# A change to a kernel

A Trainium2 kernel in raw Bass. Each change is traced through the code before it is run; then its result is given, and at the end why.

## The inputs

From the reference program:

~~~python
kernel_name = 'mk_prb_d2_jaxref_r8_d3ea71'
~~~

The reference program's inputs, by name, type and shape:

~~~text
L0_attn_x: float32 [8, 512, 128]
L0_attn_Wqkv: float32 [384, 128]
L0_attn_bqkv: float32 [384]
L0_attn_Wout: float32 [128, 128]
L0_attn_bout: float32 [128]
L0_attn_gamma: float32 [128]
L0_attn_beta: float32 [128]
L0_ffn_gate_w: float32 [8, 128]
L0_ffn_gate_up_w: float32 [8, 1024, 128]
L0_ffn_down_w: float32 [8, 128, 512]
L1_attn_Wz: float32 [2, 128, 128]
L1_attn_bz: float32 [2, 128]
L1_attn_Wh: float32 [2, 128, 128]
L1_attn_bh: float32 [2, 128]
L1_ffn_Wp: float32 [128, 128]
L1_ffn_sim_matrix: float32 [8, 128]
L1_ffn_temperature: float32 []
L1_ffn_W1: float32 [8, 128, 512]
L1_ffn_b1: float32 [8, 512]
L1_ffn_W2: float32 [8, 512, 128]
L1_ffn_b2: float32 [8, 128]
~~~

## The kernel

This version passes the check below. Parts that the changes do not touch are left out, as marked.

~~~python
import concourse.bass as bass
from concourse import mybir
from concourse.alu_op_type import AluOpType as ALU
from contextlib import ExitStack
P = 128
B, S, D = 8, 512, 128
NT = B * S // P
TPS = S // P
H, HE = 16, 8
E, F = 8, 512
FC = F // P
NBLK = 2 * NT + E
ROW = D + 2
TAG, WGT = D, D + 1
FEAT_EPS = 1e-4
LN_EPS = 1e-5
NORM_EPS = 1e-12
LOADS = 4
TPL = NT // LOADS
NXG, NYB = 6, 4
BIG = 3.0e38
class Chain:
    def __init__(self, engine, sem):
        self.engine, self.sem, self.n = engine, sem, 0
    def add(self, ins):
        ins.then_inc(self.sem, 1)
        self.n += 1
    def wait(self):
        self.engine.wait_ge(self.sem, self.n)
    def link(self, ins):
        self.add(ins)
        self.wait()
def after(engine, sem, n):
    if n > 0:
        engine.wait_ge(sem, n)
def build(nc, x_d, wqkv_d, bqkv_d, wout_d, bout_d, gamma_d, beta_d, gatew_d, gu_d, dw_d,
          wz_d, bz_d, wh_d, bh_d, wp_d, sim_d, temp_d, w1_d, b1_d, w2_d, b2_d, list0_d, list1_d, res_d, out_d):
    fp32, bf16 = mybir.dt.float32, mybir.dt.bfloat16
    i32, u32 = mybir.dt.int32, mybir.dt.uint32
    ACT = mybir.ActivationFunctionType
    AX = mybir.AxisListType
    ctx = ExitStack()
    with ctx:
        def sb(name, shape, dt=fp32):
            return ctx.enter_context(nc.sbuf_tensor(name, shape, dt))
        def sem(name):
            return ctx.enter_context(nc.semaphore(name))
        def sems(name, n=2):
            return [sem(f"{name}{k}") for k in range(n)]
# ... lines 50 to 56 left out
        big = sb("big", [P, 3 * NT * D])
# ... lines 58 to 61 left out
        scr = sb("scr", [P, 6144])
        qTb = sb("qTb", [P, 2 * S])
        tmp = sb("tmp", [P, 2048])
        ident = sb("ident", [P, P])
        ones = sb("ones", [P, NT * E])
        tri = sb("tri", [P, P])
        smask = sb("smask", [P, P + H])
        nostate = sb("nostate", [P, P + H])
        upper16 = sb("upper16", [P, P], bf16)
        ones16 = sb("ones16", [P, P], bf16)
        rev = sb("rev", [P, E])
# ... lines 73 to 87 left out
        sim = sb("sim", [E, D])
        simn = sb("simn", [E, 4])
        simT = sb("simT", [P, E])
        state = sb("state", [P, 2 * (P + H)])
        st = sb("st", [P, NT * 6])
        sto = sb("sto", [P, NBLK * E])
        ln = sb("ln", [P, 8 * NT])
        lg = sb("lg", [P, NT * E])
# ... lines 96 to 103 left out
        bex = [sb(f"bex{l}", [1, NBLK], i32) for l in range(2)]
        def part(a, at, size, n):
            return [a[:, at + k * size:at + (k + 1) * size] for k in range(n)]
        rt = part(tmp, 0, NT * E, 8)
        ex = part(scr, 0, S, 2)
        kvx = part(scr, 0, 1024, 2)
        pr = part(scr, 2048, 1024, 2)
        red = scr[:, 4096:4608]
        att = scr[:, 4608:5120]
        kq = scr[:, 5120:5632]
        aT = scr[:, 5632:6144]
        dred, sden, rden = part(lg, 0, TPS * H, 3)
        qT = part(qTb, 0, S, 2)
        stt = part(state, 0, P + H, 2)
        fa = part(scr, 0, F, 2)
        fh = part(scr, 1024, F, 2)
        hT = part(scr, 2048, F, 2)
# ... lines 121 to 125 left out
        def col(a, k):
            return a.rearrange("p (t r) -> p t r", r=ROW)[:, :, k]
        NG = gu.shape[1] // ROW
        FILL = [(gu[:, 0:NG * ROW], 0, NG), (dw[:, 0:(NBLK - NG) * ROW], NG, NBLK - NG)]
        ps = ctx.enter_context(nc.psum_tensor("ps", [P, 8 * 512], fp32))
        bank = part(ps, 0, 512, 8)
# ... lines 132 to 141 left out
        gap_ready, gap_exp, picks_ready = sem("gap_ready"), sem("gap_exp"), sem("picks_ready")
        weights_ready = sem("weights_ready")
        ranks_psum, dest_ready = sem("ranks_psum"), sem("dest_ready")
        norms_ready, sim_sq, sim_root = sem("norms_ready"), sem("sim_sq"), sem("sim_root")
        listed = sems("listed", 4)
        simn_ready, simT_psum, simT_ready = sem("simn_ready"), sem("simT_psum"), sem("simT_ready")
        qkv_psum, qkv_biased, feat_exp, feat_ready = sem("qkv_psum"), sem("qkv_biased"), sem("feat_exp"), sem("feat_ready")
        kvx_ready, tri_psum, prod_ready = sem("kvx_ready"), sem("tri_psum"), sem("prod_ready")
        kq_ready, state_psum, state_ready = sem("kq_ready"), sem("state_psum"), sem("state_ready")
        inter_psum, sums_ready, att_ready = sem("inter_psum"), sem("sums_ready"), sem("att_ready")
        qT_psum, qT_ready, aT_psum, aT_ready = sem("qT_psum"), sem("qT_ready"), sem("aT_psum"), sem("aT_ready")
        o_psum, o_ready = sem("o_psum"), sem("o_ready")
# ... lines 154 to 166 left out
        SMALL = [(wqkv, wqkv_d), (wout, wout_d), (gatew, gatew_d), (wz, wz_d), (wh, wh_d), (wp, wp_d),
                 (boutr, bout_d), (bzh[:, 0:2], bz_d), (bzh[:, 2:4], bh_d), (sim, sim_d)]
        BCAST = [(bqkvb, bqkv_d), (gammab, gamma_d), (betab, beta_d), (tempb, temp_d), (b2b, b2_d)]
        NSMALL = 16 * (len(SMALL) + len(BCAST))
# ... lines 171 to 173 left out
        lists = [list0_d, list1_d]
        def group(a, k, n=TPL):
            return a[:, k * n * D:(k + 1) * n * D].rearrange("p (t d) -> p t d", d=D)
        order = [(0, 0), (0, 1)]
        for g in range(B):
            order.append((1, g))
            if g + 2 < B:
                order.append((0, g + 2))
        @block.sync
        def _(sp):
            for k in range(LOADS):
                sp.dma_start(group(x, k), x_rows[:, k * TPL:(k + 1) * TPL, :]).then_inc(x_in[k], 16)
            sp.wait_ge(fill_ready, len(FILL))
            for l in range(2):
# ... lines 188 to 194 left out
            def load_blocks(l):
                for k in range(2):
                    sp.wait_ge(listed[2 * l + k], 16 * NT)
                for b in range(NBLK):
# ... lines 199 to 202 left out
                    if l == 0 and 8 <= b < 8 + E:
                        e = b - 8
                        for to, src in ((w1, w1_d), (w2, w2_d)):
                            sp.dma_start(to[:, e * F:(e + 1) * F], src[:, e * F:(e + 1) * F]).then_inc(w2_in, 16)
                        sp.dma_start(b1b[:, e * F:(e + 1) * F], b1_d[e * F:(e + 1) * F].partition_broadcast(P))\
                            .then_inc(w2_in, 16)
            def load_results(l):
                n = (l + 1) * NBLK
                for s in range(NYB):
                    sp.wait_ge(y_out[s], 16 * n // NYB)
                if l == 0:
                    sp.wait_ge(y_psum, n)
                else:
                    sp.wait_ge(x_added, LOADS)
                for k in range(LOADS):
                    for p in range(2):
                        sp.dma_start(group(y[p], k), res_rows[:, p * NT + k * TPL:p * NT + (k + 1) * TPL, :])\
                            .then_inc(y_in[l][k], 16)
# ... lines 221 to 226 left out
            for k in range(LOADS):
                sp.wait_ge(out_ready, k + 1)
                sp.dma_start(out_rows[:, k * TPL:(k + 1) * TPL, :], group(x, k)).then_inc(stored, 16)
            sp.wait_ge(stored, 16 * LOADS)
        @block.gpsimd
        def _(pool):
            c = Chain(pool, pool_step)
            for src, c0, n in FILL:
                c.link(pool.memset(src, 0.0))
                pool.iota(col(src.bitcast(i32), TAG), [[1, n]], base=2 * NT * P + c0, channel_multiplier=NBLK)\
                    .then_inc(fill_ready, 1)
            for to, v in ((ident, 0.0), (ones, 1.0), (tri, 1.0), (smask, 1.0), (upper16, 1.0), (ones16, 1.0),
                          (nostate, 0.0)):
                c.add(pool.memset(to[:], v))
            c.wait()
            def select(t, pattern, base, mult, op, value):
                c.add(pool.affine_select(out=t, in_=t, compare_op=op, fill=value, base=base, pattern=pattern,
                                         channel_multiplier=mult))
# ... lines 245 to 249 left out
            for v, w in ((blocks, HE), (heads, 1)):
                select(v, [[-HE, H], [0, w]], 0, 1, ALU.is_ge, 0.0)
            c.wait()
            for v, w in ((blocks, HE), (heads, 1)):
                select(v, [[HE, H], [0, w]], HE - 1, -1, ALU.is_ge, 0.0)
            c.add(pool.iota(blk_start[:], [[P, NBLK]], base=0, channel_multiplier=0,
                            allow_small_or_imprecise_dtypes=True))
            c.add(pool.iota(rev[:], [[-1, E]], base=E, channel_multiplier=0, allow_small_or_imprecise_dtypes=True))
            c.wait()
            pool.memset(r9[:, 0:1], 0.0).then_inc(consts_ready, 1)
            def tag(l, k):
                if 2 * l + k:
                    pool.wait_ge(listed[2 * l + k - 1], 16 * NT)
                c.link(pool.iota(col(xn[:].bitcast(i32), TAG), [[P, NT]], base=k * NT * P, channel_multiplier=1))
                if k == 0:
                    pool.wait_ge(weights_ready, l + 1)
                c.link(pool.tensor_copy(col(xn[:], WGT), wgt[k][:]))
            def scatter(l):
                tag(l, 0)
                pool.wait_ge(dest_ready, l + 1)
                pool.wait_ge(xn_dve, (l + 1) * NT // 2)
                pool.wait_ge(xn_act, (l + 1) * NT // 2)
                pool.wait_ge(list_filled[l], 16 * len(FILL))
                for k in range(2):
                    if k:
                        tag(l, 1)
                    for t in range(NT):
                        pool.indirect_dma_start(lists[l], bass.IndirectOffsetOnAxis(ap=dst[l][k][:, t:t + 1], axis=0),
                                                xn[:, t * ROW:(t + 1) * ROW], None).then_inc(listed[2 * l + k], 16)
            def put_result(n):
                pool.wait_ge(y_ready, n + 1)
                pool.indirect_dma_start(res_d, bass.IndirectOffsetOnAxis(ap=xg[n % NXG][:, TAG:TAG + 1].bitcast(u32), axis=0),
                                        yb[n % NYB], None).then_inc(y_out[n % NYB], 16)
            scatter(0)
            beta4 = betab[:].unsqueeze(1).to_broadcast([P, TPS, D])
            gamma4 = gammab[:].unsqueeze(1).to_broadcast([P, TPS, D])
            for g in range(B):
                c.add(pool.tensor_tensor(out=group(x, g, TPS), in0=group(x, g, TPS), in1=beta4, op=ALU.add))
            c.wait()
            for n in range(NBLK):
                put_result(n)
                if n % 8 == 7 and n // 8 < B:
                    g = n // 8
                    pool.wait_ge(o_normed, (g + 1) * TPS)
                    o = group(attn_o, g, TPS)
                    c.link(pool.tensor_tensor(out=o, in0=o, in1=gamma4, op=ALU.mult))
# ... lines 296 to 301 left out
        def _(pe):
            mm, xpose = nc.tensor.matmul, nc.tensor.transpose
            pe.wait_ge(consts_ready, 1)
            pe.wait_ge(small_in, NSMALL)
            def cols(j, n=P):
                return slice(j * n, (j + 1) * n)
            def to_channels(l):
                for g in range(B + 1):
                    if g < B:
# ... lines 311 to 314 left out
                        for j in range(TPS):
                            t = g * TPS + j
                            ins = xpose(bank[g % 2][:, cols(j)], xn[:, t * ROW:t * ROW + D], ident[:])
                        ins.then_inc(xT_psum, 1)
                    if g > 0:
                        yield g - 1
            for g in to_channels(0):
                pe.wait_ge(xT_ready, g + 1)
                for j in range(TPS):
                    t = g * TPS + j
                    ins = mm(bank[4][:, cols(t, E)], xnT[:, cols(t)], gatew[:], start=True, stop=True)
                ins.then_inc(scored, 1)
            def ranks(l):
                pe.wait_ge(picks_ready, l + 1)
                mm(bank[5][:, 0:256], upper16[:], m16[:], start=True, stop=True)
                mm(bank[5][:, 256:512], ones16[:], m16[:], start=True, stop=True).then_inc(ranks_psum, 1)
            PAIRS = (0, 2, 6)
            for u in range(NT // 2):
# ... lines 333 to 335 left out
                for k in range(2):
                    t = 2 * u + k
                    ins = mm(bank[PAIRS[u % 3] + k][:, 0:3 * D], xnT[:, cols(t)], wqkv[:], start=True, stop=True)
                ins.then_inc(qkv_psum, 1)
            def qkv(t, k):
                return big[:, (3 * t + k) * D:(3 * t + k + 1) * D]
            def running(t):
                j, pair = t % TPS, 2 * (t % 2)
                pe.wait_ge(kvx_ready, t + 1)
                after(pe, prod_ready, t - 1)
                mm(bank[pair], tri[:], kvx[t % 2][:, 0:512], start=True, stop=True)
                mm(bank[pair + 1], tri[:], kvx[t % 2][:, 512:1024], start=True, stop=True)
                if j == 0:
                    after(pe, kq_ready, t // TPS)
                mm(bank[6][:, cols(j)], tri[:], qkv(t, 1), start=True, stop=True).then_inc(tri_psum, 1)
            def across(t):
                g, j = t // TPS, t % TPS
                before = stt[(t - 1) % 2] if j else nostate[:]
                after(pe, state_ready, g * (TPS - 1) + j)
                lhs = qT[g % 2][:, cols(j)]
                mm(bank[7][:, cols(j)], lhs, before[:, 0:P], start=True, stop=True)
                ins = mm(bank[5][:, 256 + j * H:256 + (j + 1) * H], lhs, before[:, P:P + H], start=True, stop=True,
                         skip_group_check=True)
                if j == TPS - 1:
                    ins.then_inc(inter_psum, 1)
                else:
                    mm(bank[5][:, 0:P], qkv(t, 1), qkv(t, 2), start=True, stop=True, skip_group_check=True)
                    mm(bank[5][:, P:P + H], qkv(t, 1), ones[:, 0:H], start=True, stop=True,
                       skip_group_check=True).then_inc(state_psum, 1)
            def project(g):
                pe.wait_ge(att_ready, g + 1)
                pe.wait_ge(qT_ready, g + 1)
                for j in range(TPS):
                    ins = xpose(bank[4][:, cols(j)], att[:, cols(j)], ident[:])
                ins.then_inc(aT_psum, 1)
                pe.wait_ge(aT_ready, g + 1)
                for j in range(TPS):
                    mm(bank[4][:, cols(j)], ones[0:1, 0:P], boutr[:], start=True, stop=False)
                    ins = mm(bank[4][:, cols(j)], aT[:, cols(j)], wout[:], start=False, stop=True)
                ins.then_inc(o_psum, 1)
            for g in range(B):
                t = g * TPS
                running(t)
                running(t + 1)
                if g:
                    project(g - 1)
                    pe.wait_ge(o_ready, g)
                if g == 0:
                    pe.wait_ge(dest_ready, 1)
                for j in range(TPS):
                    ins = xpose(bank[4][:, cols(j)], qkv(t + j, 0), ident[:])
                ins.then_inc(qT_psum, 1)
                pe.wait_ge(qT_ready, g + 1)
                after(pe, sums_ready, g)
                across(t)
                running(t + 2)
                across(t + 1)
                running(t + 3)
                across(t + 2)
                across(t + 3)
            project(B - 1)
            def ffn(l):
                wa, wb, wid = (gu, dw[:], 2 * F) if l == 0 else (w1, w2, F)
                first = l * NBLK
                def load_xpose(n):
                    pe.wait_ge(xg_in[n % NXG], 16 * (n // NXG + 1))
                    after(pe, xgT_ready, n)
                    xpose(bank[6][:, cols(n % 2)], xg[n % NXG][:, 0:D], ident[:]).then_inc(xgT_psum, 1)
                def expert(n):
                    return pe.value_load(bex[l][0:1, n - first:n - first + 1], min_val=0, max_val=E - 1)
                def up(n, e):
                    pe.wait_ge(xgT_ready, n + 1)
                    after(pe, pre_ready if l else act_ready, n - first - 1)
                    mm(bank[n % 2], xgT[n % 2], wa[:, bass.ds(e * wid, F)], start=True, stop=True).then_inc(gate_psum, 1)
                    if l == 0:
                        after(pe, h_ready, n - 1)
                        mm(bank[2 + n % 2], xgT[n % 2], wa[:, bass.ds(e * wid + F, F)], start=True, stop=True)\
                            .then_inc(up_psum, 1)
                def down(n, e):
                    pe.wait_ge(hT_ready, n + 1)
                    after(pe, y_ready, n)
                    for fc in range(FC):
                        ins = mm(bank[7][:, cols(n % 2)], hT[n % 2][:, cols(fc)],
                                 wb[:, bass.ds(e * FC * D + fc * D, D)], start=(fc == 0), stop=(fc == FC - 1))
                    ins.then_inc(y_psum, 1)
                def xpose_h(n):
                    pe.wait_ge(h_ready, n + 1)
                    after(pe, hT_ready, n)
                    for fc in range(FC):
                        ins = xpose(bank[5][:, cols(fc)], fh[n % 2][:, cols(fc)], ident[:])
                    ins.then_inc(hT_psum, 1)
                load_xpose(first)
                e = {}
                for b in range(NBLK + 2):
                    n = first + b
                    if b + 1 < NBLK:
                        load_xpose(n + 1)
                    if b < NBLK:
                        e[b] = expert(n)
                        up(n, e[b])
                    if b >= 2:
                        down(n - 2, e.pop(b - 2))
                    if 1 <= b <= NBLK:
                        xpose_h(n - 1)
# ... lines 440 to 446 left out
            def scores(g):
                pe.wait_ge(proj_ready, g + 1)
                for j in range(TPS):
                    t = g * TPS + j
                    mm(bank[4][:, cols(t, E)], projT[g % 2][:, cols(j)], simT[:], start=True, stop=True)
                    ins = mm(bank[6][:, t:t + 1], sq[g % 2][:, cols(j)], ones[:, 0:1], start=True, stop=True)
                ins.then_inc(scored, 1)
# ... lines 454 to 460 left out
            def gru(l, g):
                n = 2 * g + l if g else l
                s = l
                after(pe, gru_scan, order.index((l, g - 1)) + 1 if g else 0)
                if l:
                    pe.wait_ge(gru_scan, order.index((0, g)) + 1)
                rhs = xnT[:, cols(g, S)] if l == 0 else gh1[g % 2]
                mm(bank[2 * s], wz[:, cols(l)], rhs, start=True, stop=True)
                mm(bank[2 * s + 1], wh[:, cols(l)], rhs, start=True, stop=True).then_inc(gru_psum, 1)
            def gru_out(g):
                pe.wait_ge(gru_scan, order.index((1, g)) + 1)
                after(pe, gruT_added, g)
                for j in range(TPS):
                    ins = xpose(bank[7][:, cols(j)], gh2[g % 2][:, cols(j)], ident[:])
                ins.then_inc(gruT_psum, 1)
# ... lines 476 to 494 left out
            def normalise(l, t):
                fn(xn[:, t * ROW:t * ROW + D], x[:, t * D:(t + 1) * D], ACT.Identity, bias=ln[:, 2 * NT + t:2 * NT + t + 1],
                   scale=ln[:, NT + t:NT + t + 1]).then_inc(xn_act, 1)
# ... lines 498 to 506 left out
                def normalise_group(k):
                    act.wait_ge(rstd_ready, (LOADS + 1) * l + k + 1)
                    for t in range(k * TPL + 1, (k + 1) * TPL, 2):
                        normalise(l, t)
# ... lines 511 to 522 left out
            def gap_exps(l):
                act.wait_ge(gap_ready, l + 1)
                fn(rs[5][:], rs[4][:], ACT.Exp).then_inc(gap_exp, 1)
# ... lines 526 to 533 left out
            def project(g):
                act.wait_ge(aT_psum, g + 1)
                fn(aT, bank[4], ACT.Copy).then_inc(aT_ready, 1)
                act.wait_ge(o_psum, g + 1)
                fn(attn_o[:, g * S:(g + 1) * S], bank[4], ACT.Copy).then_inc(o_ready, 1)
# ... lines 539 to 548 left out
            def ffn(l):
                first = l * NBLK
                def evict_x(n):
                    act.wait_ge(xgT_psum, n + 1)
                    if l:
                        after(act, gate_psum, n - 1)
                    else:
                        after(act, up_psum, n - 1)
                    fn(xgT[n % 2], bank[6][:, (n % 2) * P:(n % 2 + 1) * P], ACT.Copy).then_inc(xgT_ready, 1)
                evict_x(first)
                for b in range(NBLK):
                    n = first + b
                    if b + 1 < NBLK:
                        evict_x(n + 1)
                    if l == 0:
                        act.wait_ge(gate_psum, n + 1)
                        after(act, h_ready, n - 1)
                        fn(fa[n % 2], bank[n % 2], ACT.Gelu).then_inc(act_ready, 1)
                        if b % 2 and b // 2 < NT:
                            t0 = b // 2
                            if t0 == 0:
                                act.wait_ge(rstd_ready, LOADS + 1)
                            fn(attn_o[:, t0 * D:(t0 + 1) * D], attn_o[:, t0 * D:(t0 + 1) * D], ACT.Identity,
                               bias=ln[:, 2 * NT + t0:2 * NT + t0 + 1], scale=ln[:, NT + t0:NT + t0 + 1]).then_inc(o_normed, 1)
                    else:
                        act.wait_ge(pre_ready, b + 1)
                        after(act, hT_psum, n - 1)
                        fn(fh[n % 2], fa[n % 2], ACT.Gelu).then_inc(h_ready, 1)
# ... lines 577 to 591 left out
        def _(dve):
            v = nc.vector
            c = Chain(dve, dve_step)
            def three(a, n=E):
                return a.rearrange("p (t e) -> p t e", e=n)
            def variances(stats, k0, k1):
                st6 = stats[:, k0 * 6:k1 * 6].rearrange("p (t k) -> p t k", k=6)
                mean, var, a, b2, m2 = (ln[:, k * NT + k0:k * NT + k1] for k in (0, 3, 5, 6, 7))
                c.add(v.tensor_tensor(out=a, in0=st6[:, :, 1], in1=st6[:, :, 4], op=ALU.add))
                c.add(v.tensor_tensor(out=b2, in0=st6[:, :, 1], in1=st6[:, :, 4], op=ALU.subtract))
                c.link(v.tensor_tensor(out=m2, in0=st6[:, :, 2], in1=st6[:, :, 5], op=ALU.add))
                c.add(v.tensor_scalar(mean, a, 0.5, None, ALU.mult))
                c.link(v.tensor_tensor(out=b2, in0=b2, in1=b2, op=ALU.mult))
                c.link(v.scalar_tensor_tensor(out=m2, in0=b2, scalar=D / 4.0, in1=m2, op0=ALU.mult, op1=ALU.add))
                v.tensor_scalar(var, m2, 1.0 / D, LN_EPS, ALU.mult, ALU.add).then_inc(var_ready, 1)
            def inverse_root(r, root, value, t):
                c.link(v.reciprocal(r, root))
                c.link(v.tensor_tensor(out=t, in0=r, in1=r, op=ALU.mult))
                c.link(v.tensor_tensor(out=t, in0=t, in1=value, op=ALU.mult))
                c.link(v.tensor_scalar(t, t, -0.5, 1.5, ALU.mult, ALU.add))
                c.link(v.tensor_tensor(out=r, in0=r, in1=t, op=ALU.mult))
            def rstds(k0, k1):
                mean, rstd, shift, var, root, t = (ln[:, k * NT + k0:k * NT + k1] for k in (0, 1, 2, 3, 4, 5))
                inverse_root(rstd, root, var, t)
                v.scalar_tensor_tensor(out=shift, in0=mean, scalar=-1.0, in1=rstd, op0=ALU.mult, op1=ALU.mult)\
                    .then_inc(rstd_ready, 1)
            def normalise(l):
                for k in range(LOADS):
                    dve.wait_ge(sqrt_ready, (LOADS + 1) * l + k + 1)
                    rstds(k * TPL, (k + 1) * TPL)
                    dve.wait_ge(rstd_ready, (LOADS + 1) * l + k + 1)
                    for t in range(k * TPL, (k + 1) * TPL, 2):
                        v.tensor_scalar(xn[:, t * ROW:t * ROW + D], x[:, t * D:(t + 1) * D], ln[:, t:t + 1],
                                        ln[:, NT + t:NT + t + 1], ALU.subtract, ALU.mult).then_inc(xn_dve, 1)
            def route(l):
                eq_, cand, oh1, L2, oh2, tot, scan, dest = rt
                def per_tile(a):
                    return a[:].unsqueeze(2).to_broadcast([P, NT, E])
# ... lines 630 to 673 left out
            for k in range(LOADS):
                dve.wait_ge(x_in[k], 16)
                for t in range(k * TPL, (k + 1) * TPL):
                    c.add(v.bn_stats(st[:, t * 6:(t + 1) * 6], x[:, t * D:(t + 1) * D]))
                c.wait()
                variances(st, k * TPL, (k + 1) * TPL)
            normalise(0)
# ... lines 681 to 685 left out
            def bias(u):
                dve.wait_ge(qkv_psum, u + 1)
                pair = (0, 2, 6)[u % 3]
                v.tensor_tensor(out=big[:, 2 * u * 3 * D:(2 * u + 2) * 3 * D].rearrange("p (t c) -> p t c", t=2),
                                in0=ps[:, pair * 512:(pair + 2) * 512].rearrange("p (t c) -> p t c", t=2)[:, :, 0:3 * D],
                                in1=bqkvb[:].unsqueeze(1).to_broadcast([P, 2, 3 * D]), op=ALU.add).then_inc(qkv_biased, 1)
            bias(0)
            for u in range(NT // 2):
# ... lines 694 to 698 left out
                v.scalar_tensor_tensor(out=qk, in0=ex[u % 2].rearrange("p (t c) -> p t c", t=2), scalar=1.0, in1=qk,
                                       op0=ALU.min, op1=ALU.add).then_inc(feat_ready, 1)
            dve.wait_ge(feat_ready, NT // 2)
            def heads(a, n=HE):
                return a.rearrange("p (h c) -> p h c", c=n)
            def outer(t):
                k_, v_ = (big[:, (3 * t + i) * D:(3 * t + i + 1) * D] for i in (1, 2))
                after(dve, tri_psum, t - 1)
                v.tensor_tensor(out=kvx[t % 2].rearrange("p (h f e) -> p h f e", h=H, f=HE),
                                in0=heads(v_).unsqueeze(3).to_broadcast([P, H, HE, HE]),
                                in1=heads(k_).unsqueeze(2).to_broadcast([P, H, HE, HE]), op=ALU.mult).then_inc(kvx_ready, 1)
            def query(t):
                j, pair = t % TPS, 2 * (t % 2)
                q_ = big[:, 3 * t * D:(3 * t + 1) * D]
                dve.wait_ge(tri_psum, t + 1)
                v.tensor_tensor(out=pr[t % 2].rearrange("p (h f e) -> p h f e", h=H, f=HE),
                                in0=ps[:, pair * 512:(pair + 2) * 512].rearrange("p (h f e) -> p h f e", h=H, f=HE),
                                in1=heads(q_).unsqueeze(2).to_broadcast([P, H, HE, HE]), op=ALU.mult).then_inc(prod_ready, 1)
                dve.wait_ge(prod_ready, t + 1)
                c.add(v.tensor_reduce(out=red[:, j * D:(j + 1) * D], in_=heads(pr[t % 2]), axis=AX.X, op=ALU.add))
            def mask(t):
                g, j = t // TPS, t % TPS
                dve.wait_ge(state_psum, g * (TPS - 1) + j + 1)
                if j == 0:
                    v.tensor_tensor(out=stt[t % 2], in0=bank[5][:, 0:P + H], in1=smask[:], op=ALU.mult)\
                        .then_inc(state_ready, 1)
                else:
                    c.link(v.tensor_tensor(out=stt[t % 2], in0=bank[5][:, 0:P + H], in1=smask[:], op=ALU.mult))
                    v.tensor_tensor(out=stt[t % 2], in0=stt[t % 2], in1=stt[(t - 1) % 2], op=ALU.add)\
                        .then_inc(state_ready, 1)
            def divide(g):
                dve.wait_ge(inter_psum, g + 1)
                c.add(v.tensor_tensor(out=red, in0=red, in1=bank[7], op=ALU.add))
                v.tensor_tensor(out=sden, in0=dred, in1=bank[5][:, 256:256 + TPS * H], op=ALU.add).then_inc(sums_ready, 1)
                dve.wait_ge(sums_ready, g + 1)
                c.link(v.tensor_scalar(sden, sden, FEAT_EPS * HE ** 0.5, None, ALU.add))
                c.link(v.reciprocal(rden, sden))
                after(dve, aT_psum, g)
                v.tensor_tensor(out=heads(att), in0=heads(red), in1=rden.unsqueeze(2).to_broadcast([P, TPS * H, HE]),
                                op=ALU.mult).then_inc(att_ready, 1)
            def stats(g):
                dve.wait_ge(o_ready, g + 1)
                for t in range(g * TPS, (g + 1) * TPS):
                    c.add(v.bn_stats(sto[:, t * 6:(t + 1) * 6], attn_o[:, t * D:(t + 1) * D]))
            for g in range(B):
                t = g * TPS
                outer(t)
                outer(t + 1)
                if g:
                    divide(g - 1)
                query(t)
                outer(t + 2)
                mask(t)
                query(t + 1)
                outer(t + 3)
                mask(t + 1)
                if g:
                    stats(g - 1)
                query(t + 2)
                mask(t + 2)
                query(t + 3)
                qs = big[:, 3 * t * D:3 * (t + TPS) * D].rearrange("p (t c) -> p t c", t=TPS)[:, :, 0:D]
                v.tensor_tensor(out=kq.rearrange("p (t c) -> p t c", t=TPS), in0=bank[6].rearrange("p (t c) -> p t c", t=TPS),
                                in1=qs, op=ALU.mult).then_inc(kq_ready, 1)
                dve.wait_ge(kq_ready, g + 1)
                c.link(v.tensor_reduce(out=dred, in_=heads(kq), axis=AX.X, op=ALU.add))
            divide(B - 1)
            c.add(v.tensor_scalar(bzh2[:, 0:2], bzh[:, 0:2], -1.0, None, ALU.mult))
            c.add(v.tensor_scalar(bzh2[:, 2:4], bzh[:, 2:4], 0.5, None, ALU.add))
            c.add(v.reciprocal(rtemp[:], tempb[:]))
            simsq = tmp[0:E, 0:D]
            c.link(v.tensor_tensor(out=simsq, in0=sim[:], in1=sim[:], op=ALU.mult))
            c.link(v.tensor_reduce(out=simn[:, 3:4], in_=simsq, axis=AX.X, op=ALU.add))
            v.tensor_scalar(simn[:, 0:1], simn[:, 3:4], NORM_EPS * NORM_EPS, None, ALU.max).then_inc(sim_sq, 1)
            dve.wait_ge(sim_root, 1)
            inverse_root(simn[:, 2:3], simn[:, 1:2], simn[:, 0:1], simn[:, 3:4])
            v.tensor_scalar(sim[:], sim[:], simn[:, 2:3], None, ALU.mult).then_inc(simn_ready, 1)
            stats(B - 1)
            c.wait()
            variances(sto, 0, NT)
            dve.wait_ge(simT_psum, 1)
# ... lines 780 to 782 left out
            def ffn(l):
                first = l * NBLK
                e = {}
                def hidden(n):
                    if l == 0:
                        dve.wait_ge(up_psum, n + 1)
                        dve.wait_ge(act_ready, n + 1)
                        after(dve, hT_psum, n - 1)
                        v.tensor_tensor(out=fh[n % 2], in0=bank[2 + n % 2], in1=fa[n % 2], op=ALU.mult)\
                            .then_inc(h_ready, 1)
                    else:
                        e[n] = dve.value_load(bex[l][0:1, n - first:n - first + 1], min_val=0, max_val=E - 1)
                        dve.wait_ge(gate_psum, n + 1)
                        after(dve, h_ready, n - 1)
                        v.tensor_tensor(out=fa[n % 2], in0=bank[n % 2], in1=b1b[:, bass.ds(e[n] * F, F)], op=ALU.add)\
                            .then_inc(pre_ready, 1)
                def evict_h(n):
                    dve.wait_ge(hT_psum, n + 1)
                    after(dve, y_psum, n - 1)
                    v.tensor_copy(hT[n % 2], bank[5]).then_inc(hT_ready, 1)
                def evict_y(n):
                    dve.wait_ge(y_psum, n + 1)
                    if n >= NYB:
                        dve.wait_ge(y_out[n % NYB], 16 * (n // NYB))
                    src = bank[7][:, (n % 2) * P:(n % 2 + 1) * P]
                    if l:
                        c.link(v.tensor_tensor(out=yb[n % NYB], in0=src, in1=b2b[:, bass.ds(e.pop(n) * D, D)], op=ALU.add))
                        src = yb[n % NYB]
                    v.tensor_scalar(yb[n % NYB], src, xg[n % NXG][:, WGT:WGT + 1], None, ALU.mult).then_inc(y_ready, 1)
                for b in range(NBLK + 2):
                    n = first + b
                    if b < NBLK:
                        hidden(n)
                    if b >= 2:
                        evict_y(n - 2)
                    if 1 <= b <= NBLK:
                        evict_h(n - 1)
# ... lines 820 to 843 left out
            def gru_add(g):
                dve.wait_ge(gruT_psum, g + 1)
                v.tensor_tensor(out=x[:, g * S:(g + 1) * S], in0=x[:, g * S:(g + 1) * S], in1=bank[7], op=ALU.add)\
                    .then_inc(gruT_added, 1)
# ... lines 848 to 870 left out
def kernel(**inputs):
# ... lines 872 to 895 left out
    for name, v in laid.items():
        v = _np.ascontiguousarray(v)
        arrays[f"in_{name}"] = v
        args.append(nc.dram_tensor(f"in_{name}", v.shape, _mybir.dt.from_np(v.dtype), kind="ExternalInput").ap())
    f32 = _mybir.dt.float32
    for l in range(2):
        args.append(nc.dram_tensor(f"sorted_tokens{l}", (NBLK * P, ROW), f32, kind="Internal").ap())
    args.append(nc.dram_tensor("results", ((2 * NT + NBLK) * P, D), f32, kind="Internal").ap())
    args.append(nc.dram_tensor("out", (B, S, D), f32, kind="ExternalOutput").ap())
# ... lines 905 to 907 left out
~~~

## The check

Each version is built for the chip and then run in the instruction-level simulator with its race detector on. The run must end, and the outputs must be finite and agree with the reference within bounds. A version can fail by a data race, a semaphore race, a deadlock, NaN or inf, wrong values, a read of memory that it has not written, or a refusal by the build. The simulator fills memory that was never written with NaN and refuses most reads of bytes that still belong to an earlier tile. The race detector takes semaphore waits and drains, with what follows from them, as order. Queue order serves between TensorE's matmuls and transposes, except in the row-tile case below; on another engine it does not order a compute instruction's write after an earlier compute instruction's read, whatever the distance. It also counts as data races, when nothing orders them, two engines on one PSUM bank and 32-partition quadrant, reads included; two matmuls from different row tiles of one tiling mode into one bank and quadrant; and two Pool instructions in which different Q7 cores both read or both write the same 16 partitions, the cores being counted from each operand's start partition. A wait on an engine's compute instruction covers its earlier compute instructions. Most reads of SBUF or PSUM bytes last written under another tensor's name are refused, padding included.

## Change 1, to the kernel above

~~~diff
--- before.py
+++ after.py
@@ -19,6 +19,7 @@
 TPL = NT // LOADS
 NXG, NYB = 6, 4
 BIG = 3.0e38
+POOL_FROM = 10
 class Chain:
     def __init__(self, engine, sem):
         self.engine, self.sem, self.n = engine, sem, 0
@@ -66,7 +67,6 @@
         ones = sb("ones", [P, NT * E])
         tri = sb("tri", [P, P])
         smask = sb("smask", [P, P + H])
-        nostate = sb("nostate", [P, P + H])
         upper16 = sb("upper16", [P, P], bf16)
         ones16 = sb("ones16", [P, P], bf16)
         rev = sb("rev", [P, E])
@@ -88,7 +88,7 @@
         sim = sb("sim", [E, D])
         simn = sb("simn", [E, 4])
         simT = sb("simT", [P, E])
-        state = sb("state", [P, 2 * (P + H)])
+        state = sb("state", [P, (TPS - 1) * (P + H)])
         st = sb("st", [P, NT * 6])
         sto = sb("sto", [P, NBLK * E])
         ln = sb("ln", [P, 8 * NT])
@@ -108,13 +108,13 @@
         ex = part(scr, 0, S, 2)
         kvx = part(scr, 0, 1024, 2)
         pr = part(scr, 2048, 1024, 2)
-        red = scr[:, 4096:4608]
-        att = scr[:, 4608:5120]
-        kq = scr[:, 5120:5632]
+        red = part(scr, 4096, S, 2)
+        att = scr[:, 5120:5632]
         aT = scr[:, 5632:6144]
-        dred, sden, rden = part(lg, 0, TPS * H, 3)
+        kq = tmp[:, 0:S]
+        dred, rden = part(lg, 0, TPS * H, 2)
         qT = part(qTb, 0, S, 2)
-        stt = part(state, 0, P + H, 2)
+        stt = part(state, 0, P + H, TPS - 1)
         fa = part(scr, 0, F, 2)
         fh = part(scr, 1024, F, 2)
         hT = part(scr, 2048, F, 2)
@@ -146,7 +146,8 @@
         listed = sems("listed", 4)
         simn_ready, simT_psum, simT_ready = sem("simn_ready"), sem("simT_psum"), sem("simT_ready")
         qkv_psum, qkv_biased, feat_exp, feat_ready = sem("qkv_psum"), sem("qkv_biased"), sem("feat_exp"), sem("feat_ready")
-        kvx_ready, tri_psum, prod_ready = sem("kvx_ready"), sem("tri_psum"), sem("prod_ready")
+        kvx_ready, kvx_pool = sem("kvx_ready"), sem("kvx_pool")
+        tri_psum, ksum_psum, prod_ready = sem("tri_psum"), sem("ksum_psum"), sem("prod_ready")
         kq_ready, state_psum, state_ready = sem("kq_ready"), sem("state_psum"), sem("state_ready")
         inter_psum, sums_ready, att_ready = sem("inter_psum"), sem("sums_ready"), sem("att_ready")
         qT_psum, qT_ready, aT_psum, aT_ready = sem("qT_psum"), sem("qT_ready"), sem("aT_psum"), sem("aT_ready")
@@ -174,6 +175,15 @@
         lists = [list0_d, list1_d]
         def group(a, k, n=TPL):
             return a[:, k * n * D:(k + 1) * n * D].rearrange("p (t d) -> p t d", d=D)
+        def heads(a, n=HE):
+            return a.rearrange("p (h c) -> p h c", c=n)
+        def qkv(t, k):
+            return big[:, (3 * t + k) * D:(3 * t + k + 1) * D]
+        def outer(engine, t):
+            after(engine, tri_psum, t - 1)
+            return engine.tensor_tensor(out=kvx[t % 2].rearrange("p (h f e) -> p h f e", h=H, f=HE),
+                                        in0=heads(qkv(t, 2)).unsqueeze(3).to_broadcast([P, H, HE, HE]),
+                                        in1=heads(qkv(t, 1)).unsqueeze(2).to_broadcast([P, H, HE, HE]), op=ALU.mult)
         order = [(0, 0), (0, 1)]
         for g in range(B):
             order.append((1, g))
@@ -235,8 +245,7 @@
                 c.link(pool.memset(src, 0.0))
                 pool.iota(col(src.bitcast(i32), TAG), [[1, n]], base=2 * NT * P + c0, channel_multiplier=NBLK)\
                     .then_inc(fill_ready, 1)
-            for to, v in ((ident, 0.0), (ones, 1.0), (tri, 1.0), (smask, 1.0), (upper16, 1.0), (ones16, 1.0),
-                          (nostate, 0.0)):
+            for to, v in ((ident, 0.0), (ones, 1.0), (tri, 1.0), (smask, 1.0), (upper16, 1.0), (ones16, 1.0)):
                 c.add(pool.memset(to[:], v))
             c.wait()
             def select(t, pattern, base, mult, op, value):
@@ -281,13 +290,15 @@
                 pool.indirect_dma_start(res_d, bass.IndirectOffsetOnAxis(ap=xg[n % NXG][:, TAG:TAG + 1].bitcast(u32), axis=0),
                                         yb[n % NYB], None).then_inc(y_out[n % NYB], 16)
             scatter(0)
+            pool.wait_ge(feat_ready, NT // 2)
+            for t in range(POOL_FROM, NT):
+                outer(pool, t).then_inc(kvx_pool, 1)
             beta4 = betab[:].unsqueeze(1).to_broadcast([P, TPS, D])
             gamma4 = gammab[:].unsqueeze(1).to_broadcast([P, TPS, D])
-            for g in range(B):
-                c.add(pool.tensor_tensor(out=group(x, g, TPS), in0=group(x, g, TPS), in1=beta4, op=ALU.add))
-            c.wait()
             for n in range(NBLK):
                 put_result(n)
+                if n % 8 == 3 and n // 8 < B:
+                    c.add(pool.tensor_tensor(out=group(x, n // 8, TPS), in0=group(x, n // 8, TPS), in1=beta4, op=ALU.add))
                 if n % 8 == 7 and n // 8 < B:
                     g = n // 8
                     pool.wait_ge(o_normed, (g + 1) * TPS)
@@ -337,62 +348,81 @@
                     t = 2 * u + k
                     ins = mm(bank[PAIRS[u % 3] + k][:, 0:3 * D], xnT[:, cols(t)], wqkv[:], start=True, stop=True)
                 ins.then_inc(qkv_psum, 1)
-            def qkv(t, k):
-                return big[:, (3 * t + k) * D:(3 * t + k + 1) * D]
             def running(t):
-                j, pair = t % TPS, 2 * (t % 2)
-                pe.wait_ge(kvx_ready, t + 1)
+                pair = 2 * (t % 2)
+                if t < POOL_FROM:
+                    pe.wait_ge(kvx_ready, t + 1)
+                else:
+                    pe.wait_ge(kvx_pool, t - POOL_FROM + 1)
                 after(pe, prod_ready, t - 1)
                 mm(bank[pair], tri[:], kvx[t % 2][:, 0:512], start=True, stop=True)
-                mm(bank[pair + 1], tri[:], kvx[t % 2][:, 512:1024], start=True, stop=True)
-                if j == 0:
+                mm(bank[pair + 1], tri[:], kvx[t % 2][:, 512:1024], start=True, stop=True).then_inc(tri_psum, 1)
+            def ksums(t):
+                if t % TPS == 0:
                     after(pe, kq_ready, t // TPS)
-                mm(bank[6][:, cols(j)], tri[:], qkv(t, 1), start=True, stop=True).then_inc(tri_psum, 1)
-            def across(t):
+                mm(bank[6][:, cols(t % TPS)], tri[:], qkv(t, 1), start=True, stop=True).then_inc(ksum_psum, 1)
+            def update(t):
                 g, j = t // TPS, t % TPS
-                before = stt[(t - 1) % 2] if j else nostate[:]
                 after(pe, state_ready, g * (TPS - 1) + j)
-                lhs = qT[g % 2][:, cols(j)]
-                mm(bank[7][:, cols(j)], lhs, before[:, 0:P], start=True, stop=True)
-                ins = mm(bank[5][:, 256 + j * H:256 + (j + 1) * H], lhs, before[:, P:P + H], start=True, stop=True,
-                         skip_group_check=True)
-                if j == TPS - 1:
-                    ins.then_inc(inter_psum, 1)
-                else:
-                    mm(bank[5][:, 0:P], qkv(t, 1), qkv(t, 2), start=True, stop=True, skip_group_check=True)
-                    mm(bank[5][:, P:P + H], qkv(t, 1), ones[:, 0:H], start=True, stop=True,
-                       skip_group_check=True).then_inc(state_psum, 1)
-            def project(g):
+                if j == 1:
+                    after(pe, sums_ready, g)
+                mm(bank[5][:, 0:P], qkv(t, 1), qkv(t, 2), start=True, stop=True, skip_group_check=True)
+                mm(bank[5][:, P:P + H], qkv(t, 1), ones[:, 0:H], start=True, stop=True,
+                   skip_group_check=True).then_inc(state_psum, 1)
+            def across(g):
+                pe.wait_ge(state_ready, (g + 1) * (TPS - 1))
+                pe.wait_ge(qT_ready, g + 1)
+                after(pe, sums_ready, g)
+                for j in range(1, TPS):
+                    lhs = qT[g % 2][:, cols(j)]
+                    mm(bank[7][:, cols(j)], lhs, stt[j - 1][:, 0:P], start=True, stop=True)
+                    ins = mm(bank[5][:, 256 + j * H:256 + (j + 1) * H], lhs, stt[j - 1][:, P:P + H], start=True,
+                             stop=True, skip_group_check=True)
+                ins.then_inc(inter_psum, 1)
+            def xpose_out(g):
                 pe.wait_ge(att_ready, g + 1)
                 pe.wait_ge(qT_ready, g + 1)
                 for j in range(TPS):
                     ins = xpose(bank[4][:, cols(j)], att[:, cols(j)], ident[:])
                 ins.then_inc(aT_psum, 1)
+            def project(g):
                 pe.wait_ge(aT_ready, g + 1)
                 for j in range(TPS):
                     mm(bank[4][:, cols(j)], ones[0:1, 0:P], boutr[:], start=True, stop=False)
                     ins = mm(bank[4][:, cols(j)], aT[:, cols(j)], wout[:], start=False, stop=True)
                 ins.then_inc(o_psum, 1)
+            def xpose_q(g):
+                if g:
+                    pe.wait_ge(o_ready, g)
+                else:
+                    pe.wait_ge(picks_ready, 1)
+                for j in range(TPS):
+                    ins = xpose(bank[4][:, cols(j)], qkv(g * TPS + j, 0), ident[:])
+                ins.then_inc(qT_psum, 1)
             for g in range(B):
                 t = g * TPS
                 running(t)
+                if g:
+                    across(g - 1)
+                else:
+                    pe.wait_ge(dest_ready, 1)
+                update(t)
+                ksums(t)
                 running(t + 1)
                 if g:
+                    xpose_out(g - 1)
+                update(t + 1)
+                ksums(t + 1)
+                running(t + 2)
+                if g:
                     project(g - 1)
-                    pe.wait_ge(o_ready, g)
-                if g == 0:
-                    pe.wait_ge(dest_ready, 1)
-                for j in range(TPS):
-                    ins = xpose(bank[4][:, cols(j)], qkv(t + j, 0), ident[:])
-                ins.then_inc(qT_psum, 1)
-                pe.wait_ge(qT_ready, g + 1)
-                after(pe, sums_ready, g)
-                across(t)
-                running(t + 2)
-                across(t + 1)
+                update(t + 2)
+                ksums(t + 2)
                 running(t + 3)
-                across(t + 2)
-                across(t + 3)
+                xpose_q(g)
+                ksums(t + 3)
+            across(B - 1)
+            xpose_out(B - 1)
             project(B - 1)
             def ffn(l):
                 wa, wb, wid = (gu, dw[:], 2 * F) if l == 0 else (w1, w2, F)
@@ -699,74 +729,70 @@
                 v.scalar_tensor_tensor(out=qk, in0=ex[u % 2].rearrange("p (t c) -> p t c", t=2), scalar=1.0, in1=qk,
                                        op0=ALU.min, op1=ALU.add).then_inc(feat_ready, 1)
             dve.wait_ge(feat_ready, NT // 2)
-            def heads(a, n=HE):
-                return a.rearrange("p (h c) -> p h c", c=n)
-            def outer(t):
-                k_, v_ = (big[:, (3 * t + i) * D:(3 * t + i + 1) * D] for i in (1, 2))
-                after(dve, tri_psum, t - 1)
-                v.tensor_tensor(out=kvx[t % 2].rearrange("p (h f e) -> p h f e", h=H, f=HE),
-                                in0=heads(v_).unsqueeze(3).to_broadcast([P, H, HE, HE]),
-                                in1=heads(k_).unsqueeze(2).to_broadcast([P, H, HE, HE]), op=ALU.mult).then_inc(kvx_ready, 1)
             def query(t):
-                j, pair = t % TPS, 2 * (t % 2)
-                q_ = big[:, 3 * t * D:(3 * t + 1) * D]
+                pair = 2 * (t % 2)
                 dve.wait_ge(tri_psum, t + 1)
                 v.tensor_tensor(out=pr[t % 2].rearrange("p (h f e) -> p h f e", h=H, f=HE),
                                 in0=ps[:, pair * 512:(pair + 2) * 512].rearrange("p (h f e) -> p h f e", h=H, f=HE),
-                                in1=heads(q_).unsqueeze(2).to_broadcast([P, H, HE, HE]), op=ALU.mult).then_inc(prod_ready, 1)
+                                in1=heads(qkv(t, 0)).unsqueeze(2).to_broadcast([P, H, HE, HE]),
+                                op=ALU.mult).then_inc(prod_ready, 1)
+            def reduce(t):
+                g, j = t // TPS, t % TPS
                 dve.wait_ge(prod_ready, t + 1)
-                c.add(v.tensor_reduce(out=red[:, j * D:(j + 1) * D], in_=heads(pr[t % 2]), axis=AX.X, op=ALU.add))
+                c.add(v.tensor_reduce(out=red[g % 2][:, j * D:(j + 1) * D], in_=heads(pr[t % 2]), axis=AX.X, op=ALU.add))
             def mask(t):
                 g, j = t // TPS, t % TPS
                 dve.wait_ge(state_psum, g * (TPS - 1) + j + 1)
-                if j == 0:
-                    v.tensor_tensor(out=stt[t % 2], in0=bank[5][:, 0:P + H], in1=smask[:], op=ALU.mult)\
-                        .then_inc(state_ready, 1)
-                else:
-                    c.link(v.tensor_tensor(out=stt[t % 2], in0=bank[5][:, 0:P + H], in1=smask[:], op=ALU.mult))
-                    v.tensor_tensor(out=stt[t % 2], in0=stt[t % 2], in1=stt[(t - 1) % 2], op=ALU.add)\
-                        .then_inc(state_ready, 1)
+                ins = v.tensor_tensor(out=stt[j], in0=bank[5][:, 0:P + H], in1=smask[:], op=ALU.mult)
+                if j:
+                    c.link(ins)
+                    ins = v.tensor_tensor(out=stt[j], in0=stt[j], in1=stt[j - 1], op=ALU.add)
+                ins.then_inc(state_ready, 1)
+            def k_sums(g):
+                dve.wait_ge(ksum_psum, (g + 1) * TPS)
+                qs = big[:, 3 * g * S:3 * (g + 1) * S].rearrange("p (t c) -> p t c", t=TPS)[:, :, 0:D]
+                v.tensor_tensor(out=kq.rearrange("p (t c) -> p t c", t=TPS), in0=bank[6].rearrange("p (t c) -> p t c", t=TPS),
+                                in1=qs, op=ALU.mult).then_inc(kq_ready, 1)
+                dve.wait_ge(kq_ready, g + 1)
+                c.add(v.tensor_reduce(out=dred, in_=heads(kq), axis=AX.X, op=ALU.add))
             def divide(g):
+                r = red[g % 2]
                 dve.wait_ge(inter_psum, g + 1)
-                c.add(v.tensor_tensor(out=red, in0=red, in1=bank[7], op=ALU.add))
-                v.tensor_tensor(out=sden, in0=dred, in1=bank[5][:, 256:256 + TPS * H], op=ALU.add).then_inc(sums_ready, 1)
+                c.wait()
+                c.add(v.tensor_tensor(out=r[:, D:], in0=r[:, D:], in1=bank[7][:, D:], op=ALU.add))
+                v.tensor_tensor(out=dred[:, H:], in0=dred[:, H:], in1=bank[5][:, 256 + H:256 + TPS * H], op=ALU.add)\
+                    .then_inc(sums_ready, 1)
                 dve.wait_ge(sums_ready, g + 1)
-                c.link(v.tensor_scalar(sden, sden, FEAT_EPS * HE ** 0.5, None, ALU.add))
-                c.link(v.reciprocal(rden, sden))
+                c.link(v.tensor_scalar(rden, dred, FEAT_EPS * HE ** 0.5, None, ALU.add))
+                c.link(v.reciprocal(rden, rden))
                 after(dve, aT_psum, g)
-                v.tensor_tensor(out=heads(att), in0=heads(red), in1=rden.unsqueeze(2).to_broadcast([P, TPS * H, HE]),
+                v.tensor_tensor(out=heads(att), in0=heads(r), in1=rden.unsqueeze(2).to_broadcast([P, TPS * H, HE]),
                                 op=ALU.mult).then_inc(att_ready, 1)
             def stats(g):
                 dve.wait_ge(o_ready, g + 1)
                 for t in range(g * TPS, (g + 1) * TPS):
                     c.add(v.bn_stats(sto[:, t * 6:(t + 1) * 6], attn_o[:, t * D:(t + 1) * D]))
-            for g in range(B):
-                t = g * TPS
-                outer(t)
-                outer(t + 1)
-                if g:
+            for t in range(2):
+                outer(v, t).then_inc(kvx_ready, 1)
+            for t in range(NT):
+                g, j = t // TPS, t % TPS
+                query(t)
+                if t + 2 < POOL_FROM:
+                    outer(v, t + 2).then_inc(kvx_ready, 1)
+                reduce(t)
+                if j == 0 and g:
                     divide(g - 1)
-                query(t)
-                outer(t + 2)
-                mask(t)
-                query(t + 1)
-                outer(t + 3)
-                mask(t + 1)
-                if g:
+                if j < TPS - 1:
+                    mask(t)
+                else:
+                    k_sums(g)
+                if j == TPS - 1 and g:
                     stats(g - 1)
-                query(t + 2)
-                mask(t + 2)
-                query(t + 3)
-                qs = big[:, 3 * t * D:3 * (t + TPS) * D].rearrange("p (t c) -> p t c", t=TPS)[:, :, 0:D]
-                v.tensor_tensor(out=kq.rearrange("p (t c) -> p t c", t=TPS), in0=bank[6].rearrange("p (t c) -> p t c", t=TPS),
-                                in1=qs, op=ALU.mult).then_inc(kq_ready, 1)
-                dve.wait_ge(kq_ready, g + 1)
-                c.link(v.tensor_reduce(out=dred, in_=heads(kq), axis=AX.X, op=ALU.add))
             divide(B - 1)
             c.add(v.tensor_scalar(bzh2[:, 0:2], bzh[:, 0:2], -1.0, None, ALU.mult))
             c.add(v.tensor_scalar(bzh2[:, 2:4], bzh[:, 2:4], 0.5, None, ALU.add))
             c.add(v.reciprocal(rtemp[:], tempb[:]))
-            simsq = tmp[0:E, 0:D]
+            simsq = tmp[0:E, S:S + D]
             c.link(v.tensor_tensor(out=simsq, in0=sim[:], in1=sim[:], op=ALU.mult))
             c.link(v.tensor_reduce(out=simn[:, 3:4], in_=simsq, axis=AX.X, op=ALU.add))
             v.tensor_scalar(simn[:, 0:1], simn[:, 3:4], NORM_EPS * NORM_EPS, None, ALU.max).then_inc(sim_sq, 1)
~~~

### Trace

1. Hunks in order.
- Adds `POOL_FROM = 10`; removes `nostate` and its memset.
- `state` becomes 3 slots of 144 (`stt[0..2]`).
- `red` becomes two slots at scr 4096..5119; `att` moves to 5120, `kq` to tmp 0..511; `sden` goes, `rden` moves inside `lg`.
- New semaphores `kvx_pool` and `ksum_psum`.
- `heads`, `qkv` and `outer` become shared. Pool computes `outer` for t=10..31.
- Pool's beta adds move into the result loop, at n%8==3.
- PE: `running`, `ksums`, `update`, `across`, `xpose_out`, `project` and `xpose_q`, with a new group order. Banks 0-7 are used.
- DVE: one loop over t with `query`, `reduce`, `mask`, `k_sums`, `divide`; `simsq` moves to tmp columns 512..639.

2. kvx slots: does a producer overwrite one still being read? `after(engine, tri_psum, t - 1)` asks for `running(t-2)`, and `.then_inc(tri_psum, 1)` sits on its second matmul. For t=10, Pool waits for 9, meaning `running(8)`, which itself waited for DVE's `kvx_ready` 9. DVE's last call is at t=7 (t+2=9), so `kvx_ready` ends at 10 and `running(9)` asks for 10. `running(10)` asks for `kvx_pool` 1 and `running(31)` for 22; Pool makes 22 increments. The counts match.

3. Pool operands: `pool.wait_ge(feat_ready, NT // 2)` waits for all 16 DVE increments, and these cover the earlier `bias` writes of v. kvx and big are SBUF, so GpSimd's ban on PSUM is not touched. Pool reaches this line after `scatter(0)`, whose visible waits concern routing and normalisation, not attention. No cycle appears.

4. Beta adds: x group g gets its add at n=8g+3. At n=8g+7, `c.link(... gamma4 ...)` waits for the whole Pool chain, the add included, before the rest of that group's work. The lines after it (296 to 301) are left out. Reads of x by normalisation were awaited in `scatter(0)` through `xn_dve` and `xn_act`. No fault follows from the printed lines.

5. pr slots: `outer(v, t + 2)` now precedes `reduce(t)`, so `kvx_ready` no longer covers that reduce. Can `query(t+2)` overwrite pr before `reduce(t)` has read it? query(2) needs reduce(0): `mask(1)` has `c.link`, which waits for it. query(3) needs reduce(1): the same link. query(4) needs reduce(2): the link in `mask(2)`. query(5) needs reduce(3): `divide(0)` at t=4 has `c.wait()`. query(6) needs reduce(4): the same wait, as reduce(4) precedes it. Later groups repeat this pattern, so pr is ordered.

6. kq, dred and rden: `k_sums(0)` waits for `ksum_psum` 4, and PE issued those matmuls after `pe.wait_ge(dest_ready, 1)`; how route uses tmp and lg is left out, so only the printed order is claimed. The next `kq` write follows the `c.wait()` in `divide`, which covers the old reduce. `dred` is read by the linked `tensor_scalar` before the next `k_sums`. `rden` is read by the `att` multiply; the `o_ready` wait in `stats` follows that through PE and ACT.

7. stt slots: `across(g-1)` reads stt[0..2] after `state_ready` 3g. The next write of stt[0] is `mask(4g)`, which waits for `state_psum` 3g+1, set by `update(4g)`, issued after `across(g-1)` on PE. The three slots are safe. `nostate` has no reader left: j=0 needs no inter-tile term, and `divide` adds only columns from D and from H.

8. Bank 4: PE's order per group is `xpose_out(g-1)`, `project(g-1)`, `xpose_q(g)`, with waits on qT_ready g, aT_ready g and o_ready g. That is the old order of ACT's evictions; the ACT loop is left out in part. The first `xpose_q(0)` follows the dest_ready wait. Bank 6 is held by `kq_ready` at j=0, and bank 7 by `sums_ready` in `across`.

9. Bank 5 is used by `update` (columns 0..143), by `across` (272..319), by `mask` reading 0..143, and by `divide` reading `bank[5][:, 256 + H:256 + TPS * H]`. All span 128 partitions, so disjoint columns do not help: the Trainium skill states that PSUM is to be guarded by bank and quadrant, not address, and that a TensorE write against a VectorE read at disjoint columns collides. The removed PE code had `after(pe, sums_ready, g)` before the group's first `across`, hence before its first state matmul. Where does that wait stand now?

10. Group 1 by hand, t=4. PE issues `running(4)`, then `across(0)`: state_ready>=3, qT_ready>=1, sums_ready 0 (skipped). Its last matmul increments inter_psum to 1. Next comes `update(4)` with g=1, j=0: `after(pe, state_ready, 3)`, already met. The other wait is `if j == 1: after(pe, sums_ready, g)`, which does not run for j=0. PE therefore writes bank 5 columns 0..143 at once.

11. DVE at t=4: `query(4)` waits for tri_psum 5, incremented before `across(0)`. `reduce(4)` waits for prod_ready 5. `divide(0)` waits for inter_psum 1 and its own chain, adds bank 7 into `r`, then reads bank 5 columns 272..319 and increments sums_ready to 1.

12. Can anything order `update(4)` and that read? Write before read would need DVE to have awaited state_psum 4 or a later PE event; its first such wait is in `mask(4)`, after `divide(0)`. Read before write would need PE to have awaited sums_ready 1 or a later DVE event before `update(4)`. PE's highest DVE waits then are state_ready 3 (`mask(2)`), kvx_ready 5 (`outer(4)`, issued at t=2) and prod_ready 3. None reaches `divide(0)`. Neither direction is ordered.

13. Does the j==1 wait help? `update(5)` waits for state_ready 4, set by `mask(4)`, already after `divide(0)` on DVE. The sums_ready wait there guards nothing further. The unordered pair recurs for g=1..7; only the final `divide(B - 1)` has no following update.

14. Weighing: kvx, pr, stt and the moved buffers close on the printed waits. The pair left open is `update(4g)` writing bank 5 against `divide(g-1)` reading it, released by the same inter_psum event with no wait between. The race detector counts two engines on one bank and quadrant. Arithmetic is otherwise consistent and no deadlock shows. The forecast is a data race, met first in group 1.

Verdict before the run: it fails with a data race (chance of passing: 8 in 100).

### Result

The version failed with a data race.

~~~text
PsumBankConflict: PSUM bank conflict (core 0): DVE READ(ps) and the earlier PE WRITE(ps) both use PSUM bank 5, partitions 0-31, and nothing orders them: the earlier instruction is PE instruction #130 and engine DVE is only synchronized with PE instructions through #128.
Prior Instruction I-1701 :  PE Matmult out=[dt.float32@ps_set+2688:[[4096, 128], [1, 16]]] in=[dt.float32@ones_set:[[256, 128], [1, 16]], dt.float32@big_set+1664:[[12288, 128], [1, 128]]] start_tensor_calc=True stop_tensor_calc=True tile_size=(128, 128) tile_position=(0, 0)  update:S[state_psum]++1
Current Instruction I-13190 : DVE TensorTensor out=[dt.float32@lg_set+16:[[256, 128], [1, 48]]] in=[dt.float32@lg_set+16:[[256, 128], [1, 48]], dt.float32@ps_set+2832:[[4096, 128], [1, 48]]] op=AluOpType.add  update:S[sums_ready]++1
~~~

## Trying a fix

Steps 9 to 12 found this fault. The message's PE write at ps+2688 is columns 128..143 of bank 5, the `ones` matmul of `update`; the DVE read at ps+2832 starts at column 272, in `divide`. The `sums_ready` wait belongs at j=0, not `if j == 1:`.

~~~diff
--- before.py
+++ after.py
@@ -365,5 +365,5 @@
                 g, j = t // TPS, t % TPS
                 after(pe, state_ready, g * (TPS - 1) + j)
-                if j == 1:
+                if j == 0:
                     after(pe, sums_ready, g)
                 mm(bank[5][:, 0:P], qkv(t, 1), qkv(t, 2), start=True, stop=True, skip_group_check=True)
~~~

With the wait at j=0, `update(4g)` writes bank 5 only after `divide(g-1)` has read it, and j=1 to 3 follow on PE. A deadlock is the new risk: `divide(g-1)` reaches `sums_ready` after `running(4g)` and `across(g-1)`, both issued earlier, and its later `aT_psum` wait is for g-1, from the preceding group. Banks 4, 6 and 7 keep their own waits. A fault in the moved buffers or left-out lines could still show. Chance of passing: 88 in 100.

The patched version passed the check.

One detail above is wrong: `update` is issued only for j=0 to 2, so after `update(4g)` only j=1 and j=2 follow. The run confirms that the wait at j=0 orders the bank 5 pair for this check; the patched version was not run on a chip. The patch cures the fault. It gives up PE's overlap of `update(4g)`, `ksums(4g)` and `running(4g+1)` with the first part of `divide(g-1)`. A `sums_ready` wait between `across(g - 1)` and `update(t)` in the group loop would serve equally.

## Why change 1 failed

The rule comes from the check: two engines on one PSUM bank and 32-partition quadrant need an order, whatever the columns.

The earlier version kept the bank safe with `after(pe, sums_ready, g)` before the group's first `across`, hence before its first state matmul.

The Trainium skill's PSUM page reports that a TensorE write and a VectorE read that overlap in time on one bank and quadrant raise `PSUM_COLLISION`, with wrong reads. So a chip can return wrong values here.

The trace in hindsight. The forecast was right, by the real cause. Steps 10 to 12 decided it.

Step 14 is false in "released by the same inter_psum event": only `divide(0)` waits for `inter_psum`; `update(4)` waits for `state_ready` and follows `across(0)` in PE's queue.

The slot counts of steps 2, 5 and 7 recount correctly. Steps 4, 6 and 8 rested partly on left-out lines; the patched version keeps those parts and passes, which settles them for this check. The trace named no second fault, and the run showed none.

To carry over. When a wait that freed a PSUM bank is moved to a later matmul, find the first write to any column of that bank, in the quadrants that the other engine uses, that can now come before the wait. Check that it is still ordered after the other engine's last access there, by this wait or another.
